# Two graph network layers with row normalisation over a dense adjacency matrix

A Trainium2 kernel in raw Bass, and a series of changes to it. Each change is traced through the code, then its result is given.

The schedule lists fit `NB = 8` row blocks of 512, so `HB = 4`. SyncE streams 512 x 512 chunks of the adjacency matrix into a ring of six slots; ScalarE rounds each chunk into `hi`, VectorE writes the remainder into `lo` over the same bytes as `raw`, and TensorE multiplies both with split operands into PSUM banks. Columns below `LEAD` are summed side by side first; their sums pass through `turned` and `nat` to become `v`, then `o`, then the normalised first-layer rows, and the second layer repeats the pattern with the `z2` and `y` products before the store. Explicit semaphores order everything: `s_raw` counts landed loads per slot, `s_hi` and `s_lo` count the finished instructions of the split, `s_rel` counts released chunks in `rank` order, and `s_tz`, `s_n`, `s_os` and `s_nat` pass the turning buffers and banks between engines.

## The inputs

The reference program's inputs, by name, type and shape:

~~~text
x: float32 [4096, 128]
adj: float32 [4096, 4096]
L0_gnn_d_list: float32 [3, 4096]
L0_gnn_weight: float32 [128, 128]
L0_gnn_filt: float32 [3, 4096]
L0_gnn_bias: float32 [128]
L1_gnn_W_in: float32 [128, 128]
L1_gnn_W_out: float32 [128, 128]
~~~

## The kernel

This version passes the check below.

~~~python
from contextlib import ExitStack
import concourse.bass as bass
from concourse import mybir
F32 = mybir.dt.float32
F32R = mybir.dt.float32r
BF16 = mybir.dt.bfloat16
ALU = mybir.AluOpType
ACT = mybir.ActivationFunctionType
AX_X = mybir.AxisListType.X
P = 128
TPB = 4
BLK = P * TPB
RING = 6
EPS = 1e-5
LINE = 4 * BLK
WARM = 13
LEAD = 4
def graph_kernel(nc, x_b, adj_b, adjT_b, coef_t, W0, bias, W_in, W_out, ident_d, out):
    NB = adj_b.shape[0]
    NT = NB * TPB
    KD = coef_t.shape[2]
    HB = NB // 2
    lead = [(J, I) for J in range(NB - 2) for I in range(LEAD)]
    lead += [(J, I) for I in range(LEAD) for J in (NB - 2, NB - 1)]
    phase1 = lead + [((I + 1 + k) % NB, I) for I in range(LEAD, NB) for k in range(NB)]
    phase2 = []
    for I in range(NB - 2, -1, -1):
        both, alone = list(range(NB - 1, I, -1)), list(range(I + 1)) if I < LEAD else []
        while both or alone:
            if alone:
                phase2.append((alone.pop(0), I))
            if len(both) > 1 or not alone:
                phase2.append((both.pop(0), I))
    z2_rows = [[("z2", I, J) for J in range(HB, NB)] for I in range(NB)]
    y_rows = [[("y", J, I) for J in range(I + 1)] for I in range(NB)]
    rest = [("z2", I, J) for I in range(NB - 1, -1, -1) for J in range(HB)] + sum(z2_rows[:HB], [])
    for I in range(HB):
        rest += y_rows[I] + z2_rows[HB + I]
    rest += sum(y_rows[HB:], [])
    N1 = len(phase1)
    N2 = N1 + len(phase2)
    N4 = N2 + len(rest)
    chunks = phase1 + phase2 + [c[1:] for c in rest]
    is_z2 = [False] * N2 + [c[0] == "z2" for c in rest]
    last1 = [max(n for n in range(N1) if chunks[n][1] == I) for I in range(NB)]
    x_from = [min(n for n in range(N1) if chunks[n][0] == J) for J in range(NB)]
    HELD = [N1 - 4, N1 - 3, N1 - 2]
    first2 = {I: min(N1 + k for k, c in enumerate(phase2) if c[1] == I) for I in range(NB - 1)}
    last2 = {I: N1 + k for k, (J, I) in enumerate(phase2) if J == I + 1}
    last4 = [n for n in range(N2, N4) if not is_z2[n] and chunks[n][0] == chunks[n][1]]
    last_z2 = [max(n for n in range(N2, N4) if is_z2[n] and chunks[n][1] == J) for J in range(NB)]
    last_sum = [max(n for n in range(N2, N4) if is_z2[n] and chunks[n][0] // HB == k) for k in range(2)]
    w_out_at = {last_z2[J] + (3 + J - HB if J >= HB else 2): J for J in range(NB)}
    w_in_at = {last4[I] + 3: I for I in range(NB - 1)}
    assert not set(w_out_at) & set(w_in_at)
    NAT_H, NAT_Y = {}, {}
    for k, n in enumerate(sorted(list(w_out_at) + list(w_in_at))):
        if n in w_out_at:
            NAT_H[w_out_at[n]] = 2 * NB - LEAD + k
        else:
            NAT_Y[w_in_at[n]] = 2 * NB - LEAD + k
    NAT_Y[NB - 1] = 4 * NB - LEAD - 1
    both = [n for n in range(N1, N2) if chunks[n][0] > chunks[n][1]]
    y_behind, y_rest = {}, list(both)
    for n in range(N1 + 3, N2):
        y_behind[n] = [m for m in y_rest if m <= n - (2 if n >= N1 + 6 else 3)]
        y_rest = y_rest[len(y_behind[n]):]
    y_at = {m: n for n in y_behind for m in y_behind[n]}
    save_at = {I: y_at.get(last2[I], N2 + 1) + (2 if I > NB - 4 else 3) for I in range(NB - 1)}
    turn1 = {28: 0}
    for I in range(1, NB - 1):
        turn1[LEAD * NB + I if I < LEAD else last1[I] + 2] = I
    v_from = {n + 2: turn1[n] for n in turn1}
    v_from[N1 + 1] = NB - 1
    diag1 = {last1[I] + 4: I for I in range(LEAD, NB - 1)}
    def held(n):
        return chunks[n][1] >= LEAD and (chunks[n][0] == chunks[n][1] or n in HELD)
    rank = {}
    def ranked(n):
        rank[n] = len(rank) + 1
    for n in range(N1):
        if not held(n):
            ranked(n)
        if n in diag1:
            ranked(last1[diag1[n]])
    for n in HELD + [N1 - 1]:
        ranked(n)
    for n in range(N1, N2):
        if n not in both:
            ranked(n)
        for m in y_behind.get(n, []):
            ranked(m)
    for n in y_rest + list(range(N2, N4)):
        ranked(n)
    parts = [TPB if n == 0 else 2 if n < LEAD * NB else 1 for n in range(N4)]
    order = sorted(rank, key=rank.get)
    slot_of, landed, landings = [], [], [0] * RING
    for n in range(N4):
        slot = n if n < RING else slot_of[order[n - RING]]
        landings[slot] += 16
        slot_of.append(slot)
        landed.append(landings[slot])
    def with_sums(n):
        J, I = chunks[n]
        return J <= I and I >= LEAD if n < N1 else n < N2 or is_z2[n]
    hi_at, lo_at = [], []
    hi_count = lo_count = 0
    for n in range(N4):
        hi_at.append([hi_count + (t if n < LEAD * NB or with_sums(n) else 0) + 1 for t in range(TPB)])
        lo_at.append([lo_count + t * parts[n] // TPB + 1 for t in range(TPB)])
        hi_count, lo_count = hi_at[n][-1], lo_at[n][-1]
    NAT_O = NB
    def o_saved(I):
        return 2 * NB - 1 - LEAD - I
    with ExitStack() as ctx:
        def sb(name, shape, dt=F32):
            return ctx.enter_context(nc.sbuf_tensor(name, shape, dt))
        def pb(name, banks):
            return ctx.enter_context(nc.psum_tensor(name, [P, banks, BLK], F32))
        def sem(name):
            return ctx.enter_context(nc.semaphore(name))
        CHUNK = 4 * TPB * BLK
        ring_at = nc.sbuf_top // LINE * LINE - 2 * RING * CHUNK
        raw, lo, hi = [], [], []
        for r in range(RING):
            at = ring_at + 2 * r * CHUNK
            raw.append(nc.alloc_sbuf_tensor_at(f"raw{r}", [P, TPB, BLK], F32, offset=at))
            lo.append(nc.alloc_sbuf_tensor_at(f"lo{r}", [P, TPB, BLK], F32R, offset=at))
            hi.append(nc.alloc_sbuf_tensor_at(f"hi{r}", [P, TPB, BLK], F32R, offset=at + CHUNK))
        pair_at = -(-nc.sbuf_base // LINE) * LINE
        sb("unused", [P, (pair_at - nc.sbuf_base) // 32 * 8])
        x_hi = sb("x_hi", [P, NT, P], F32R)
        x_lo = sb("x_lo", [P, NT, P], F32R)
        v_hi = sb("v_hi", [P, NT, P], F32R)
        v_lo = sb("v_lo", [P, NT, P], F32R)
        rows = sb("rows", [P, NT, P])
        part = sb("part", [P, NB - 1, BLK])
        turned = sb("turned", [P, 2, BLK])
        last_z2_turned = sb("last_z2_turned", [P, BLK])
        w0 = sb("w0", [P, P])
        w_in = sb("w_in", [P, P])
        w_out = sb("w_out", [P, P])
        ident = sb("ident", [P, P])
        bias_b = sb("bias_b", [P, P])
        coef = sb("coef", [P, 2, KD, NT])
        ctmp = sb("ctmp", [P, KD, NT])
        scale = sb("scale", [P, NT])
        sums = sb("sums", [P, 2, NT, NB])
        deg = sb("deg", [P, 2, NT])
        dtmp = sb("dtmp", [P, 3, NT])
        eps = sb("eps", [P, 1])
        stats = sb("stats", [P, TPB, 6])
        mv = sb("mv", [P, 2, TPB, 2])
        std = sb("std", [P, 2, TPB])
        rstd = sb("rstd", [P, 2, TPB])
        newt = sb("newt", [P, TPB])
        shift = sb("shift", [P, 2, TPB])
        warm = sb("warm", [P, BLK], BF16)
        assert nc.sbuf_base <= ring_at
        accA = pb("accA", 2)
        accB = pb("accB", 2)
        nat = pb("nat", 2)
        accC = pb("accC", 2)
        z_acc = [accA[:, 0], accA[:, 1], accC[:, 0], accC[:, 1]][:LEAD]
        z_acc += [accA[:, I % 2] for I in range(LEAD, NB)]
        z2_acc = [accC[:, 0], accC[:, 1], accB[:, 1], accB[:, 0]]
        s_x = [sem(f"x_loaded{b}") for b in range(NB)]
        s_early = sem("w0_and_coef_loaded")
        s_small = sem("small_loaded")
        s_raw = [sem(f"raw_loaded{r}") for r in range(RING)]
        s_st = sem("out_stored")
        s_warm = sem("warm_ready")
        s_xhi = sem("x_hi_ready")
        s_hi = sem("hi_ready")
        s_pool = sem("pool_step")
        s_xlo = sem("x_lo_ready")
        s_sc = sem("scale_ready")
        s_tz = sem("turned_by_act")
        s_vhi = sem("v_hi_ready")
        s_ys = sem("y_part_saved")
        s_std = sem("deviation_ready")
        s_lh = sem("last_half_turned")
        s_out = sem("out_ready")
        s_x0 = sem("parts_of_x_block_0_ready")
        s_lo = sem("lo_ready")
        s_v = sem("v_ready")
        s_os = sem("o_taken")
        s_ty = sem("turned_y_ready")
        s_nat = sem("nat_read")
        s_x1 = sem("x1_ready")
        s_var = sem("variance_ready")
        s_rs = sem("scale_shift_ready")
        s_fin = sem("last_tiles_ready")
        s_hl = sem("last_z2_added")
        s_dve = sem("dve_step")
        s_rel = sem("chunks_released")
        s_z1 = sem("z_done")
        s_o = sem("o_done")
        s_n = sem("nat_filled")
        last_bank = [accB[:, 0], accB[:, 1], accC[:, 0], accC[:, 1]]
        early = [(w0[:], W0), (coef[:], coef_t)]
        small = [(ident[:], ident_d),
                 (bias_b[:], bias.rearrange("(a f) -> a f", a=1).broadcast_to([P, P])),
                 (w_out[:], W_out), (w_in[:], W_in)]
        block = ctx.enter_context(nc.Block())
        def block_of(I):
            return slice(TPB * I, TPB * I + TPB)
        def store(queue, I, tiles):
            lo_t, hi_t = TPB * I + tiles[0], TPB * I + tiles[-1] + 1
            queue.dma_start(out[P * lo_t:P * hi_t, :].rearrange("(t p) f -> p t f", p=P),
                            rows[:, lo_t:hi_t, :]).then_inc(s_st, 16)
        @block.sync
        def _(sp):
            def load(n):
                if n >= RING:
                    sp.wait_ge(s_rel, n - RING + 1)
                a, b = chunks[n]
                src = adj_b if is_z2[n] else adjT_b
                sp.dma_start(raw[slot_of[n]][:], src[a, b]).then_inc(s_raw[slot_of[n]], 16)
            def load_x(b):
                sp.dma_start(rows[:, block_of(b)], x_b[b]).then_inc(s_x[b], 16)
            load_x(0)
            for n in range(N4):
                for b in range(1, NB):
                    if n == x_from[b] - 1:
                        load_x(b)
                load(n)
                if 22 <= n < 22 + len(early):
                    dst, src = early[n - 22]
                    sp.dma_start(dst, src).then_inc(s_early, 16)
                if LEAD * NB + 4 <= n < LEAD * NB + 4 + len(small):
                    dst, src = small[n - LEAD * NB - 4]
                    sp.dma_start(dst, src).then_inc(s_small, 16)
                if n - 16 in last4:
                    r = last4.index(n - 16)
                    sp.wait_ge(s_out, r + 1)
                    store(sp, r, range(TPB))
            for r in range(NB - 1):
                if last4[r] + 16 >= N4:
                    sp.wait_ge(s_out, r + 1)
                    store(sp, r, range(TPB))
            sp.wait_ge(s_fin, 1)
            store(sp, NB - 1, range(0, 2))
            sp.wait_ge(s_st, 16 * (NB + 1))
        @block.scalar
        def _(act):
            def split(n):
                slot = slot_of[n]
                K, C = chunks[n]
                act.wait_ge(s_raw[slot], landed[n])
                if with_sums(n):
                    to = sums[:, 1 if is_z2[n] else 0]
                    for t in range(TPB):
                        nc.scalar.activation(hi[slot][:, t], raw[slot][:, t], ACT.Copy,
                                             accum_out=to[:, TPB * K + t, C:C + 1]).then_inc(s_hi, 1)
                elif n < LEAD * NB:
                    for t in range(TPB):
                        nc.scalar.activation(hi[slot][:, t], raw[slot][:, t], ACT.Copy).then_inc(s_hi, 1)
                else:
                    nc.scalar.activation(hi[slot][:], raw[slot][:], ACT.Copy).then_inc(s_hi, 1)
            def turn_z(I):
                if I < LEAD:
                    act.wait_ge(s_rel, rank[last1[I]])
                else:
                    act.wait_ge(s_z1, I - LEAD + 1)
                if I >= 2:
                    act.wait_ge(s_n, I - 1)
                nc.scalar.activation(turned[:, I % 2], z_acc[I], ACT.Copy).then_inc(s_tz, 1)
            def v_first(I):
                if I == 0:
                    act.wait_ge(s_sc, 1)
                act.wait_ge(s_n, I + 1)
                for t in range(TPB):
                    row = TPB * I + t
                    last = nc.scalar.activation(v_hi[:, row], nat[:, I % 2, P * t:P * t + P], ACT.Identity,
                                                scale=scale[:, row:row + 1])
                last.then_inc(s_vhi, 1)
            def turn_h(J):
                act.wait_ge(s_rel, rank[last_z2[J]])
                if NAT_H[J] < 2 * NB - LEAD + 2:
                    act.wait_ge(s_x1, NB)
                act.wait_ge(s_n, NAT_H[J] - 1)
                nc.scalar.activation(last_z2_turned[:] if J == NB - 1 else turned[:, NAT_H[J] % 2], z2_acc[J % HB],
                                     ACT.Copy).then_inc(s_tz, 1)
            def save_y(I):
                act.wait_ge(s_rel, rank[last2[I]])
                act.wait_ge(s_os, o_saved(I))
                nc.scalar.activation(part[:, I], accA[:, I % 2], ACT.Copy).then_inc(s_ys, 1)
            def deviation(k):
                act.wait_ge(s_var, k + 1)
                nc.scalar.activation(std[:, k % 2], mv[:, k % 2, :, 1], ACT.Sqrt,
                                     bias=eps[:, 0:1]).then_inc(s_std, 1)
            def put_out(k, r, tiles):
                act.wait_ge(s_rs, k - NB + 1)
                for t in tiles:
                    row = TPB * r + t
                    last = nc.scalar.activation(rows[:, row], rows[:, row], ACT.Identity,
                                                bias=shift[:, k % 2, t:t + 1], scale=rstd[:, k % 2, t:t + 1])
                last.then_inc(s_out, 1)
            def x_first(b):
                act.wait_ge(s_x[b], 16)
                nc.scalar.activation(x_hi[:, block_of(b)], rows[:, block_of(b)], ACT.Copy).then_inc(s_xhi, 1)
            for n in range(N4):
                for b in range(1, NB):
                    if n == x_from[b] - 1:
                        x_first(b)
                split(n)
                if n in turn1:
                    turn_z(turn1[n])
                if n == N1:
                    turn_z(NB - 1)
                if n in v_from:
                    v_first(v_from[n])
                for I in range(NB - 1, -1, -1):
                    if n == (N1 + 4 if I == NB - 1 else last2[I] + (5 if I == NB - 2 else 4)):
                        deviation(NB - 1 - I)
                for I in range(NB - 2, -1, -1):
                    if n == save_at[I]:
                        save_y(I)
                if n - 1 in w_out_at:
                    turn_h(w_out_at[n - 1])
                for r in range(NB - 1):
                    if n == last4[r] + 8:
                        deviation(NB + r)
                for r in range(NB - 1):
                    if n == min(last4[r] + 10, N4 - 1):
                        put_out(NB + r, r, range(TPB))
            act.wait_ge(s_rel, rank[N4 - 1])
            act.wait_ge(s_n, NAT_Y[NB - 1] - 1)
            for at in (slice(0, P), slice(P, 4 * P)):
                nc.scalar.activation(turned[:, 1, at], accA[:, 1, at], ACT.Copy).then_inc(s_lh, 1)
            deviation(2 * NB - 1)
            act.wait_ge(s_fin, 2)
            store(nc.scalar, NB - 1, range(2, 4))
        @block.gpsimd
        def _(pool):
            for b in range(1, NB):
                pool.wait_ge(s_xhi, b)
                nc.gpsimd.tensor_tensor(x_lo[:, block_of(b)], rows[:, block_of(b)], x_hi[:, block_of(b)],
                                        ALU.subtract).then_inc(s_xlo, 1)
            pool.wait_ge(s_early, 16 * len(early))
            nc.gpsimd.tensor_tensor(ctmp[:], coef[:, 0], coef[:, 1], ALU.mult).then_inc(s_pool, 1)
            pool.wait_ge(s_pool, 1)
            nc.gpsimd.tensor_tensor(ctmp[:], ctmp[:], coef[:, 0], ALU.mult).then_inc(s_pool, 1)
            pool.wait_ge(s_pool, 2)
            for k in range(1, KD):
                to = s_sc if k == KD - 1 else s_pool
                first = ctmp[:, 0] if k == 1 else scale[:]
                nc.gpsimd.tensor_tensor(scale[:], first, ctmp[:, k], ALU.add).then_inc(to, 1)
                if k < KD - 1:
                    pool.wait_ge(s_pool, k + 2)
        @block.vector
        def _(dve):
            steps = [0]
            def then(ins):
                steps[0] += 1
                ins.then_inc(s_dve, 1)
                dve.wait_ge(s_dve, steps[0])
            def low(n):
                slot = slot_of[n]
                size = TPB // parts[n]
                for k in range(parts[n]):
                    at = slice(size * k, size * (k + 1))
                    dve.wait_ge(s_hi, hi_at[n][size * (k + 1) - 1])
                    nc.vector.tensor_tensor(lo[slot][:, at], raw[slot][:, at], hi[slot][:, at],
                                            ALU.subtract).then_inc(s_lo, 1)
            def x_start():
                dve.wait_ge(s_x[0], 16)
                nc.vector.tensor_copy(x_hi[:, block_of(0)], rows[:, block_of(0)]).then_inc(s_x0, 1)
                dve.wait_ge(s_x0, 1)
                nc.vector.tensor_tensor(x_lo[:, block_of(0)], rows[:, block_of(0)], x_hi[:, block_of(0)],
                                        ALU.subtract).then_inc(s_x0, 1)
            def inverse(k, at):
                a, b, c = dtmp[:, 0, at], dtmp[:, 1, at], dtmp[:, 2, at]
                then(nc.vector.tensor_reduce(a, sums[:, k, at], AX_X, ALU.add))
                then(nc.vector.tensor_scalar(b, a, 0.0, None, ALU.is_gt))
                then(nc.vector.tensor_tensor(c, a, b, ALU.mult))
                then(nc.vector.tensor_scalar(b, b, -1.0, 1.0, ALU.mult, ALU.add))
                then(nc.vector.tensor_tensor(a, b, c, ALU.add))
                then(nc.vector.reciprocal(deg[:, k, at], a))
            def biased(b):
                if b == 0:
                    dve.wait_ge(s_small, 16 * len(small))
                dve.wait_ge(s_xlo, NB - 1)
                for t in range(TPB * b, TPB * b + TPB):
                    last = nc.vector.tensor_tensor(rows[:, t], rows[:, t], bias_b[:], ALU.add)
                then(last)
            def v_block(I):
                dve.wait_ge(s_vhi, I + 1)
                for t in range(TPB):
                    row = TPB * I + t
                    last = nc.vector.scalar_tensor_tensor(v_lo[:, row], nat[:, I % 2, P * t:P * t + P],
                                                          scale[:, row:row + 1], v_hi[:, row], ALU.mult, ALU.subtract)
                last.then_inc(s_v, 1)
            def o_part(I):
                dve.wait_ge(s_rel, rank[last1[I]])
                nc.vector.tensor_copy(part[:, I], accB[:, I % 2]).then_inc(s_os, 1)
            def o_sum(I):
                u = 2 * NB - 1 - I
                if I >= LEAD - 2:
                    dve.wait_ge(s_n, u - 1)
                if I == NB - 1:
                    dve.wait_ge(s_v, NB)
                    dve.wait_ge(s_rel, rank[N1 - 1])
                    nc.vector.tensor_copy(turned[:, u % 2], accB[:, I % 2]).then_inc(s_os, 1)
                    return
                dve.wait_ge(s_o, NB - 1 - I)
                if I < LEAD:
                    of = accB[:, I % 2].rearrange("p (t n) -> p t n", t=TPB)
                    to = turned[:, u % 2].rearrange("p (t f) -> p t f", t=TPB)
                    for a in range(0, P, 32):
                        for b in range(0, P, 32):
                            last = nc.vector.transpose(to[b:b + 32, :, a:a + 32], of[a:a + 32, :, b:b + 32])
                    last.then_inc(s_os, 1)
                    return
                dve.wait_ge(s_os, o_saved(I) - 1)
                nc.vector.tensor_tensor(turned[:, u % 2], accB[:, I % 2], part[:, I], ALU.add).then_inc(s_os, 1)
            def moments(k, I, tiles):
                for t in tiles:
                    last = nc.vector.bn_stats(stats[:, t], rows[:, TPB * I + t])
                then(last)
                for t in tiles:
                    last = nc.vector.bn_aggr(mv[:, k % 2, t], stats[:, t])
                last.then_inc(s_var, 1)
            def inverse_std(k):
                dve.wait_ge(s_std, k + 1)
                r, var, q = rstd[:, k % 2], mv[:, k % 2, :, 1], newt[:]
                then(nc.vector.reciprocal(r, std[:, k % 2]))
                then(nc.vector.scalar_tensor_tensor(q, var, EPS, r, ALU.add, ALU.mult))
                then(nc.vector.scalar_tensor_tensor(q, q, -0.5, r, ALU.mult, ALU.mult))
                then(nc.vector.scalar_tensor_tensor(r, q, 1.5, r, ALU.add, ALU.mult))
            def x1_block(I):
                k = NB - 1 - I
                if I < LEAD:
                    dve.wait_ge(s_os, o_saved(I))
                    then(nc.vector.tensor_tensor(rows[:, block_of(I)], rows[:, block_of(I)],
                                                 turned[:, (NB + k) % 2].rearrange("p (t f) -> p t f", t=TPB), ALU.add))
                else:
                    dve.wait_ge(s_n, NAT_O + k + 1)
                    nc.vector.tensor_tensor(rows[:, block_of(I)], nat[:, k % 2].rearrange("p (t f) -> p t f", t=TPB),
                                            rows[:, block_of(I)], ALU.add).then_inc(s_nat, 1)
                    dve.wait_ge(s_nat, k + 1)
                moments(k, I, range(TPB))
            def x1_parts(I):
                k = NB - 1 - I
                inverse_std(k)
                for t in range(TPB):
                    last = nc.vector.tensor_scalar(rows[:, TPB * I + t], rows[:, TPB * I + t], mv[:, k % 2, t, 0:1],
                                                   rstd[:, k % 2, t:t + 1], ALU.subtract, ALU.mult)
                then(last)
                then(nc.vector.tensor_copy(x_hi[:, block_of(I)], rows[:, block_of(I)]))
                nc.vector.tensor_tensor(x_lo[:, block_of(I)], rows[:, block_of(I)], x_hi[:, block_of(I)],
                                        ALU.subtract).then_inc(s_x1, 1)
            def h_tile(J, t, bank):
                row = TPB * J + t
                return nc.vector.scalar_tensor_tensor(rows[:, row], bank[:, P * t:P * t + P], deg[:, 0, row:row + 1],
                                                      rows[:, row], ALU.mult, ALU.add)
            def h_block(J):
                dve.wait_ge(s_n, NAT_H[J] + 1)
                dve.wait_ge(s_x1, NB)
                for t in range(2 if J == NB - 1 else TPB):
                    last = h_tile(J, t, nat[:, NAT_H[J] % 2])
                last.then_inc(s_nat, 1)
            def y_sum(r):
                dve.wait_ge(s_rel, rank[last4[r]])
                dve.wait_ge(s_n, NAT_Y[r] - 1)
                nc.vector.tensor_tensor(turned[:, NAT_Y[r] % 2], accA[:, r % 2], part[:, r], ALU.add).then_inc(s_ty, 1)
            def update(r, t, bank):
                row = TPB * r + t
                return nc.vector.scalar_tensor_tensor(rows[:, row], bank[:, P * t:P * t + P], deg[:, 1, row:row + 1],
                                                      rows[:, row], ALU.mult, ALU.add)
            def out_block(k, r):
                e = NAT_Y[r]
                if k >= NB + 2:
                    dve.wait_ge(s_out, k - NB - 1)
                dve.wait_ge(s_n, e + 1)
                for t in range(TPB):
                    last = update(r, t, nat[:, e % 2])
                last.then_inc(s_nat, 1)
                dve.wait_ge(s_nat, e + 1 - NB)
                moments(k, r, range(TPB))
            def out_scale(k):
                inverse_std(k)
                nc.vector.scalar_tensor_tensor(shift[:, k % 2], mv[:, k % 2, :, 0], -1.0, rstd[:, k % 2],
                                               ALU.mult, ALU.mult).then_inc(s_rs, 1)
            nc.vector.memset(warm[:], 0.0).then_inc(s_warm, 1)
            then(nc.vector.memset(eps[:], EPS))
            for n in range(N4):
                if n == 0:
                    x_start()
                low(n)
                if n in v_from and n < N1:
                    v_block(v_from[n])
                for I in range(NB - 1):
                    if n == last1[I] + 7 and I >= LEAD:
                        o_part(I)
                if n >= 44 and (n - 44) % 3 == 0 and (n - 44) // 3 < NB:
                    biased((n - 44) // 3)
                if n == N1:
                    v_block(NB - 1)
                if n == N1 + 2:
                    o_sum(NB - 1)
                if n == N1 + 3:
                    x1_block(NB - 1)
                    o_sum(NB - 2)
                    x1_parts(NB - 1)
                if n == N1 + 4:
                    x1_block(NB - 2)
                if n == N1 + 5:
                    x1_parts(NB - 2)
                for I in range(NB - 3, -1, -1):
                    if n == last2[I] + (3 if I == NB - 3 else 2):
                        o_sum(I)
                    if n == last2[I] + 4:
                        x1_block(I)
                        x1_parts(I)
                if n == N2:
                    inverse(0, slice(0, NT))
                if n - 3 in w_out_at:
                    h_block(w_out_at[n - 3])
                for k in range(2):
                    if n == last_sum[k] + 1:
                        inverse(1, slice(HB * TPB * k, HB * TPB * (k + 1)))
                for r in range(NB - 1):
                    if n == last4[r] + 8:
                        out_scale(NB + r)
                    if n == last4[r] + 6:
                        out_block(NB + r, r)
                    if n == last4[r] + 3:
                        y_sum(r)
            r = NB - 1
            k = NB + r
            dve.wait_ge(s_out, k - NB - 1)
            for t in (2, 3):
                dve.wait_ge(s_n, NAT_Y[r] + t - 1)
                last = h_tile(r, t, nat[:, t % 2])
            last.then_inc(s_hl, 1)
            for t in range(TPB):
                dve.wait_ge(s_n, NAT_Y[r] + 2 + t + 1)
                if t == 2:
                    dve.wait_ge(s_hl, 1)
                last = update(r, t, last_bank[t])
            then(last)
            moments(k, r, range(TPB))
            inverse_std(k)
            for t in range(TPB):
                row = TPB * r + t
                last = nc.vector.tensor_scalar(rows[:, row], rows[:, row], mv[:, k % 2, t, 0:1],
                                               rstd[:, k % 2, t:t + 1], ALU.subtract, ALU.mult)
                if t % 2:
                    last.then_inc(s_fin, 1)
        @block.tensor
        def _(pe):
            def by_hi(acc, r_hi, r_lo, K, n, t, first):
                h = hi[slot_of[n]]
                if t == 0 or hi_at[n][t] > hi_at[n][t - 1]:
                    pe.wait_ge(s_hi, hi_at[n][t])
                nc.tensor.matmul(acc, r_hi[:, TPB * K + t], h[:, t], start=(first and t == 0), stop=False)
                if n == 0 and t == 0:
                    pe.wait_ge(s_x0, 2)
                elif n in x_from and t == 0:
                    pe.wait_ge(s_xlo, K)
                nc.tensor.matmul(acc, r_lo[:, TPB * K + t], h[:, t], start=False, stop=False)
            def by_lo(acc, r_hi, K, n, t, last):
                if t == 0 or lo_at[n][t] > lo_at[n][t - 1]:
                    pe.wait_ge(s_lo, lo_at[n][t])
                return nc.tensor.matmul(acc, r_hi[:, TPB * K + t], lo[slot_of[n]][:, t], start=False,
                                        stop=(last and t == TPB - 1))
            def product(acc, r_hi, r_lo, K, n, first, last):
                for t in range(TPB):
                    by_hi(acc, r_hi, r_lo, K, n, t, first)
                for t in range(TPB):
                    mm = by_lo(acc, r_hi, K, n, t, last)
                return mm
            def lead_hi(n, t):
                J, I = chunks[n]
                by_hi(z_acc[I], x_hi, x_lo, J, n, t, J == 0)
            def lead_lo(n, t):
                J, I = chunks[n]
                mm = by_lo(z_acc[I], x_hi, J, n, t, n == last1[I])
                if t == TPB - 1:
                    mm.then_inc(s_rel, 1)
            def lead_product(n):
                for t in range(TPB):
                    lead_hi(n, t)
                    if n == 0 and t:
                        lead_lo(n, t - 1)
                    if n >= 2 and t < 2:
                        lead_lo(n - 1, t + 2)
                for t in range(TPB - 1 if n == 0 else 0, TPB if n in (0, LEAD * NB - 1) else 2):
                    lead_lo(n, t)
            def room(e):
                if 2 <= e < NB + 2:
                    pe.wait_ge(s_v, e - 1)
                elif e >= NB + 2:
                    pe.wait_ge(s_nat, e - NB - 1)
            def by_rows(e, of, w, tiles=range(TPB)):
                room(e)
                for t in tiles:
                    to = slice(P * t, P * t + P)
                    mm = nc.tensor.matmul(nat[:, e % 2, to], of[:, to], w[:], start=True, stop=True)
                mm.then_inc(s_n, 1)
            def transposes(e):
                room(e)
                for t in range(TPB):
                    to = slice(P * t, P * t + P)
                    mm = nc.tensor.transpose(nat[:, e % 2, to], turned[:, e % 2, to], ident[:])
                mm.then_inc(s_n, 1)
            def turn_z(I):
                pe.wait_ge(s_tz, I + 1)
                if I == 0:
                    pe.wait_ge(s_early, 16 * len(early))
                by_rows(I, turned[:, I % 2], w0)
            def turn_o(I):
                pe.wait_ge(s_os, o_saved(I))
                if I == NB - 1:
                    pe.wait_ge(s_small, 16 * len(small))
                transposes(NAT_O + NB - 1 - I)
            def o_product(n, first, last):
                J, I = chunks[n]
                pe.wait_ge(s_v, J + 1)
                return product(accB[:, I % 2], v_hi, v_lo, J, n, first, last)
            def o_first(n):
                J, I = chunks[n]
                if J == 0 and I >= LEAD + 2:
                    pe.wait_ge(s_os, I - LEAD - 1)
                return o_product(n, J == 0, J == I)
            def y_product(n):
                J, I = chunks[n]
                pe.wait_ge(s_x1, NB - J)
                if J == NB - 1:
                    pe.wait_ge(s_tz, NB)
                    if I <= NB - 4:
                        pe.wait_ge(s_ys, NB - 3 - I)
                product(accA[:, I % 2], x_hi, x_lo, J, n, J == NB - 1, J == I + 1).then_inc(s_rel, 1)
            pe.wait_ge(s_warm, 1)
            for _ in range(WARM):
                nc.tensor.matmul(accB[:, 0], warm[:, 0:P], warm[:], start=True, stop=True)
            for n in range(N1):
                J, I = chunks[n]
                if n == 0:
                    pe.wait_ge(s_x0, 1)
                elif n in x_from:
                    pe.wait_ge(s_xhi, J)
                if I < LEAD:
                    lead_product(n)
                else:
                    first = J == (I + 1) % NB
                    if first:
                        pe.wait_ge(s_tz, I - 1 if I - 2 >= LEAD else I % 2 + 1)
                    mm = product(z_acc[I], x_hi, x_lo, J, n, first, n == last1[I])
                    if J > I:
                        mm.then_inc(s_rel, 1)
                    elif J == I:
                        mm.then_inc(s_z1, 1)
                    elif n not in HELD:
                        o_first(n).then_inc(s_rel, 1)
                if n in turn1:
                    turn_z(turn1[n])
                if n in diag1:
                    o_first(last1[diag1[n]]).then_inc(s_rel, 1)
            o_first(HELD[0]).then_inc(s_rel, 1)
            turn_z(NB - 1)
            o_first(HELD[1]).then_inc(s_rel, 1)
            o_first(HELD[2]).then_inc(s_rel, 1)
            o_first(N1 - 1).then_inc(s_rel, 1)
            for n in range(N1, N2):
                J, I = chunks[n]
                if n == first2[I]:
                    pe.wait_ge(s_os, o_saved(I + 2))
                mm = o_product(n, n == first2[I], n == last2[I])
                if n == last2[I]:
                    mm.then_inc(s_o, 1)
                elif J <= I:
                    mm.then_inc(s_rel, 1)
                if n == N1:
                    turn_o(NB - 1)
                for m in y_behind.get(n, []):
                    y_product(m)
                if n == N1 + 3:
                    turn_o(NB - 2)
                for I in range(NB - 3, LEAD - 1, -1):
                    if n == last2[I] + (3 if I == NB - 3 else 2):
                        turn_o(I)
            for m in y_rest:
                y_product(m)
            for n in range(N2, N4):
                if is_z2[n]:
                    I, J = chunks[n]
                    pe.wait_ge(s_x1, NB - I)
                    first = I == (NB - 1 if J < HB else 0)
                    if first and J in (HB - 2, HB - 1):
                        pe.wait_ge(s_os, o_saved(HB - 1 - J))
                    elif first and J >= HB:
                        pe.wait_ge(s_tz, NB + J - HB + 1)
                    product(z2_acc[J % HB], x_hi, x_lo, I, n, first, n == last_z2[J]).then_inc(s_rel, 1)
                else:
                    J, I = chunks[n]
                    if J == 0 and I < 2:
                        pe.wait_ge(s_ys, NB - 1)
                    elif J == 0:
                        pe.wait_ge(s_ty, I - 1)
                    product(accA[:, I % 2], x_hi, x_lo, J, n, J == 0, J == I).then_inc(s_rel, 1)
                if n in w_out_at:
                    J = w_out_at[n]
                    pe.wait_ge(s_tz, NB + J + 1)
                    if J < NB - 1:
                        by_rows(NAT_H[J], turned[:, NAT_H[J] % 2], w_out)
                    else:
                        by_rows(NAT_H[J], last_z2_turned, w_out, range(2))
                if n in w_in_at:
                    I = w_in_at[n]
                    pe.wait_ge(s_ty, I + 1)
                    by_rows(NAT_Y[I], turned[:, NAT_Y[I] % 2], w_in)
            pe.wait_ge(s_nat, NAT_Y[NB - 1] - NB)
            for t in (2, 3):
                to = slice(P * t, P * t + P)
                nc.tensor.matmul(nat[:, t % 2, to], last_z2_turned[:, to], w_out[:], start=True, stop=True).then_inc(s_n, 1)
            for t in range(TPB):
                to = slice(P * t, P * t + P)
                pe.wait_ge(s_lh, 1 if t == 0 else 2)
                nc.tensor.matmul(last_bank[t][:, to], turned[:, 1, to], w_in[:], start=True,
                                 stop=True).then_inc(s_n, 1)
def kernel(x, adj, L0_gnn_d_list, L0_gnn_weight, L0_gnn_filt, L0_gnn_bias, L1_gnn_W_in, L1_gnn_W_out):
    import numpy as np
    import concourse.bacc as bacc
    from concourse import mybir
    from concourse.bass_utils import run_bass_kernel_spmd
    x, adj = np.asarray(x), np.asarray(adj)
    N, F = x.shape
    NB, NT = N // BLK, N // P
    levels = [np.asarray(a).reshape(-1, NT, P).transpose(2, 0, 1) for a in (L0_gnn_d_list, L0_gnn_filt)]
    arrays = {
        "x_b": x.reshape(NB, TPB, P, F).transpose(0, 2, 1, 3),
        "adj_b": adj.reshape(NB, TPB, P, NB, BLK).transpose(0, 3, 2, 1, 4),
        "adjT_b": adj.reshape(NB, BLK, NB, TPB, P).transpose(2, 0, 4, 3, 1),
        "coef_t": np.stack(levels, axis=1),
        "W0": np.asarray(L0_gnn_weight),
        "bias": np.asarray(L0_gnn_bias),
        "W_in": np.asarray(L1_gnn_W_in),
        "W_out": np.asarray(L1_gnn_W_out),
        "ident": np.eye(P, dtype=np.float32),
    }
    nc = bacc.Bacc("TRN2", target_bir_lowering=False, num_devices=1)
    named, args = {}, []
    for name, a in arrays.items():
        named[f"in_{name}"] = np.ascontiguousarray(a)
        args.append(nc.dram_tensor(f"in_{name}", a.shape, mybir.dt.from_np(a.dtype), kind="ExternalInput").ap())
    args.append(nc.dram_tensor("out", (N, F), mybir.dt.float32, kind="ExternalOutput").ap())
    graph_kernel(nc, *args)
    return run_bass_kernel_spmd(nc, [named], core_ids=[0]).results[0]["out"]
~~~

## The check

Each version is built for the chip and then run in the instruction-level simulator with its race detector on. The run must end, and the outputs must be finite and agree with the reference within bounds. A version can fail by a data race (a PSUM bank conflict among them), a semaphore race, a deadlock, NaN or inf, wrong values, a read of memory that it has not written, or a refusal by the build. The simulator fills memory that was never written with NaN and refuses most reads of bytes that still belong to an earlier tile.

## Change 1, to the kernel above

~~~diff
--- before.py
+++ after.py
@@ -14,7 +14,7 @@
 EPS = 1e-5
 LINE = 4 * BLK
 WARM = 13
-LEAD = 4
+LEAD = 5
 def graph_kernel(nc, x_b, adj_b, adjT_b, coef_t, W0, bias, W_in, W_out, ident_d, out):
     NB = adj_b.shape[0]
     NT = NB * TPB
@@ -67,9 +67,9 @@
         y_rest = y_rest[len(y_behind[n]):]
     y_at = {m: n for n in y_behind for m in y_behind[n]}
     save_at = {I: y_at.get(last2[I], N2 + 1) + (2 if I > NB - 4 else 3) for I in range(NB - 1)}
-    turn1 = {28: 0}
+    turn1 = {LEAD * NB - 4: 0}
     for I in range(1, NB - 1):
-        turn1[LEAD * NB + I if I < LEAD else last1[I] + 2] = I
+        turn1[LEAD * (NB - 1) + 4 + I if I < LEAD else last1[I] + 2] = I
     v_from = {n + 2: turn1[n] for n in turn1}
     v_from[N1 + 1] = NB - 1
     diag1 = {last1[I] + 4: I for I in range(LEAD, NB - 1)}
@@ -161,8 +161,8 @@
         accB = pb("accB", 2)
         nat = pb("nat", 2)
         accC = pb("accC", 2)
-        z_acc = [accA[:, 0], accA[:, 1], accC[:, 0], accC[:, 1]][:LEAD]
-        z_acc += [accA[:, I % 2] for I in range(LEAD, NB)]
+        z_acc = [accA[:, 0], accA[:, 1], accC[:, 0], accC[:, 1], accB[:, 0], accB[:, 1]][:LEAD]
+        z_acc += [accA[:, (I - LEAD) % 2] for I in range(LEAD, NB)]
         z2_acc = [accC[:, 0], accC[:, 1], accB[:, 1], accB[:, 0]]
         s_x = [sem(f"x_loaded{b}") for b in range(NB)]
         s_early = sem("w0_and_coef_loaded")
@@ -228,8 +228,8 @@
                 if 22 <= n < 22 + len(early):
                     dst, src = early[n - 22]
                     sp.dma_start(dst, src).then_inc(s_early, 16)
-                if LEAD * NB + 4 <= n < LEAD * NB + 4 + len(small):
-                    dst, src = small[n - LEAD * NB - 4]
+                if LEAD * NB <= n < LEAD * NB + len(small):
+                    dst, src = small[n - LEAD * NB]
                     sp.dma_start(dst, src).then_inc(s_small, 16)
                 if n - 16 in last4:
                     r = last4.index(n - 16)
@@ -647,7 +647,7 @@
                 else:
                     first = J == (I + 1) % NB
                     if first:
-                        pe.wait_ge(s_tz, I - 1 if I - 2 >= LEAD else I % 2 + 1)
+                        pe.wait_ge(s_tz, I - 1 if I - 2 >= LEAD else I - LEAD + 1)
                     mm = product(z_acc[I], x_hi, x_lo, J, n, first, n == last1[I])
                     if J > I:
                         mm.then_inc(s_rel, 1)
~~~

The change leads with five columns instead of four, putting the fifth column's sums in `accB[:, 0]` and renumbering the turns, small loads and `z_acc` banks that follow from it. Two things are to be checked: whether `turn_z(4)` has read `accB[:, 0]` before `o_first` overwrites it, and whether every write to a half of `turned`, `turned[:, 1]` at the end included, follows its previous reader.

With `NB = 8`, chunks 4, 9, 14, 19, 24, 29, 38 and 39 sum column 4 in `accB[:, 0]`. ACT's `turn_z(4)`, after `split(43)`, waits for `rank[last1[4]]` = 40, reads the bank and raises `s_tz` to 5. Column 5's `o_first` uses `accB[:, 1]`; the first into `accB[:, 0]` is column 6's, at chunk 49. TensorE's own `turn_z(4)`, after chunk 43, has waited for `s_tz` >= 5, so the read is over.

The `nat` products are numbered e = 0 to 25, and each adds one to `s_n`. Writers of half e % 2 wait for `s_n` >= e - 1, which covers product e - 2. `o_sum(2)`, `o_sum(1)` and `o_sum(0)` follow `x1_block` readers on their own engine, closed by `then`; e = 11 and 12 wait for `s_x1` >= 8.

The last `turned[:, 1]` writes ask `s_n` >= 25, while e = 25, `NAT_Y[6]`, reads that half. They also wait for `rank[N4 - 1]`. That product is issued five chunks before chunk `N4 - 1`, and the Trainium skill's TensorE page has matmuls complete in program order.

Verdict: it passes the check.

Result: the version passed the check.

## Change 2, to the kernel above

~~~diff
--- before.py
+++ after.py
@@ -13,9 +13,9 @@
 RING = 6
 EPS = 1e-5
 LINE = 4 * BLK
-WARM = 13
+WARM = 16
 LEAD = 4
-def graph_kernel(nc, x_b, adj_b, adjT_b, coef_t, W0, bias, W_in, W_out, ident_d, out):
+def graph_kernel(nc, x_t, adj_b, adjT_b, coef_t, W0, bias, W_in, W_out, ident_d, out):
     NB = adj_b.shape[0]
     NT = NB * TPB
     KD = coef_t.shape[2]
@@ -97,7 +97,7 @@
     slot_of, landed, landings = [], [], [0] * RING
     for n in range(N4):
         slot = n if n < RING else slot_of[order[n - RING]]
-        landings[slot] += 16
+        landings[slot] += 16 if n else 0
         slot_of.append(slot)
         landed.append(landings[slot])
     def with_sums(n):
@@ -167,6 +167,7 @@
         s_x = [sem(f"x_loaded{b}") for b in range(NB)]
         s_early = sem("w0_and_coef_loaded")
         s_small = sem("small_loaded")
+        s_piece = [sem(f"first_chunk_half_loaded{h}") for h in range(2)]
         s_raw = [sem(f"raw_loaded{r}") for r in range(RING)]
         s_st = sem("out_stored")
         s_warm = sem("warm_ready")
@@ -209,6 +210,10 @@
             lo_t, hi_t = TPB * I + tiles[0], TPB * I + tiles[-1] + 1
             queue.dma_start(out[P * lo_t:P * hi_t, :].rearrange("(t p) f -> p t f", p=P),
                             rows[:, lo_t:hi_t, :]).then_inc(s_st, 16)
+        def load_half(queue, h):
+            J, I = chunks[0]
+            at = slice(2 * h, 2 * h + 2)
+            queue.dma_start(raw[0][:, at], adjT_b[J, I, :, at]).then_inc(s_piece[h], 16)
         @block.sync
         def _(sp):
             def load(n):
@@ -218,13 +223,16 @@
                 src = adj_b if is_z2[n] else adjT_b
                 sp.dma_start(raw[slot_of[n]][:], src[a, b]).then_inc(s_raw[slot_of[n]], 16)
             def load_x(b):
-                sp.dma_start(rows[:, block_of(b)], x_b[b]).then_inc(s_x[b], 16)
+                sp.dma_start(rows[:, block_of(b)], x_t[:, block_of(b)]).then_inc(s_x[b], 16)
             load_x(0)
             for n in range(N4):
                 for b in range(1, NB):
                     if n == x_from[b] - 1:
                         load_x(b)
-                load(n)
+                if n == 0:
+                    load_half(sp, 0)
+                else:
+                    load(n)
                 if 22 <= n < 22 + len(early):
                     dst, src = early[n - 22]
                     sp.dma_start(dst, src).then_inc(s_early, 16)
@@ -247,7 +255,8 @@
             def split(n):
                 slot = slot_of[n]
                 K, C = chunks[n]
-                act.wait_ge(s_raw[slot], landed[n])
+                if n:
+                    act.wait_ge(s_raw[slot], landed[n])
                 if with_sums(n):
                     to = sums[:, 1 if is_z2[n] else 0]
                     for t in range(TPB):
@@ -255,6 +264,8 @@
                                              accum_out=to[:, TPB * K + t, C:C + 1]).then_inc(s_hi, 1)
                 elif n < LEAD * NB:
                     for t in range(TPB):
+                        if n == 0:
+                            act.wait_ge(s_piece[t // 2], 16)
                         nc.scalar.activation(hi[slot][:, t], raw[slot][:, t], ACT.Copy).then_inc(s_hi, 1)
                 else:
                     nc.scalar.activation(hi[slot][:], raw[slot][:], ACT.Copy).then_inc(s_hi, 1)
@@ -300,6 +311,7 @@
             def x_first(b):
                 act.wait_ge(s_x[b], 16)
                 nc.scalar.activation(x_hi[:, block_of(b)], rows[:, block_of(b)], ACT.Copy).then_inc(s_xhi, 1)
+            load_half(nc.scalar, 1)
             for n in range(N4):
                 for b in range(1, NB):
                     if n == x_from[b] - 1:
@@ -642,19 +654,16 @@
                     pe.wait_ge(s_x0, 1)
                 elif n in x_from:
                     pe.wait_ge(s_xhi, J)
-                if I < LEAD:
-                    lead_product(n)
-                else:
-                    first = J == (I + 1) % NB
-                    if first:
-                        pe.wait_ge(s_tz, I - 1 if I - 2 >= LEAD else I % 2 + 1)
-                    mm = product(z_acc[I], x_hi, x_lo, J, n, first, n == last1[I])
-                    if J > I:
-                        mm.then_inc(s_rel, 1)
-                    elif J == I:
-                        mm.then_inc(s_z1, 1)
-                    elif n not in HELD:
-                        o_first(n).then_inc(s_rel, 1)
+                first = J == ((I + 1) % NB if I >= LEAD else 0)
+                if first and I >= LEAD:
+                    pe.wait_ge(s_tz, I - 1 if I - 2 >= LEAD else I % 2 + 1)
+                mm = product(z_acc[I], x_hi, x_lo, J, n, first, n == last1[I])
+                if I < LEAD or J > I:
+                    mm.then_inc(s_rel, 1)
+                elif J == I:
+                    mm.then_inc(s_z1, 1)
+                elif n not in HELD:
+                    o_first(n).then_inc(s_rel, 1)
                 if n in turn1:
                     turn_z(turn1[n])
                 if n in diag1:
@@ -731,7 +740,7 @@
     NB, NT = N // BLK, N // P
     levels = [np.asarray(a).reshape(-1, NT, P).transpose(2, 0, 1) for a in (L0_gnn_d_list, L0_gnn_filt)]
     arrays = {
-        "x_b": x.reshape(NB, TPB, P, F).transpose(0, 2, 1, 3),
+        "x_t": x.reshape(NT, P, F).transpose(1, 0, 2),
         "adj_b": adj.reshape(NB, TPB, P, NB, BLK).transpose(0, 3, 2, 1, 4),
         "adjT_b": adj.reshape(NB, BLK, NB, TPB, P).transpose(2, 0, 4, 3, 1),
         "coef_t": np.stack(levels, axis=1),
~~~

The change loads chunk 0 as two halves from two queues under `s_piece`, lays `x` out as `x_t`, lengthens the warm-up and replaces `lead_product` with `product`. Two things are to be checked: whether `landed[n]` for each later chunk in slot 0 matches what `s_raw[0]` reaches when that chunk lands, and whether `s_rel` rises in `rank` order, only after a chunk's last matmul.

Chunk 6 is the first to reuse slot 0, since `order[0]` is 0. Chunk 0 adds nothing to `landings[0]`, so `landed[6]` is 16. The two `load_half` transfers raise only `s_piece`, so `load(6)` gives `s_raw[0]` its first 16; every later load in the slot adds 16 to count and semaphore alike. A load waits for the release of its slot's previous chunk, so the 16 that completes each value is that chunk's own. Chunk 0 is ordered by `act.wait_ge(s_piece[t // 2], 16)`, and `x_t[:, block_of(b)]` delivers the same `[P, TPB, F]` block as `x_b[b]`.

`product` issues four `by_hi` pairs, then four `by_lo`, and returns the last matmul. Where `I < LEAD or J > I` that matmul raises `s_rel`. Of the rest, where `J < I` the later `o_first` raises it, and a diagonal chunk raises `s_z1`, then `s_rel` when `diag1` or the tail runs its `o_first`. `ranked` walks this same sequence, ending phase 1 with `HELD + [N1 - 1]`. TensorE matmuls complete in program order, by the Trainium skill's TensorE page, so each count means its chunk's last reader has finished.

Verdict: it passes the check.

Result: the version passed the check.

## Change 3, to the kernel above

~~~diff
--- before.py
+++ after.py
@@ -97,7 +97,7 @@
     slot_of, landed, landings = [], [], [0] * RING
     for n in range(N4):
         slot = n if n < RING else slot_of[order[n - RING]]
-        landings[slot] += 16
+        landings[slot] += 16 if n else 0
         slot_of.append(slot)
         landed.append(landings[slot])
     def with_sums(n):
~~~

The change makes chunk 0 add nothing to `landings`, so that `landed` for chunk 0 and for every later chunk in its slot is 16 lower. Two things are to be checked: whether `split(0)` reads `raw[0]` only after `load(0)` has filled it, and whether each later chunk in slot 0 waits for a value of `s_raw[0]` that only its own load can complete.

`landings[slot] += 16 if n else 0` leaves `landings[0]` at 0, so `landed[0]` is 0. `split(0)` is ACT's first work, because the earliest `x_first` runs at `x_from[1] - 1` = 3. Its `act.wait_ge(s_raw[slot], landed[n])` asks `s_raw[0]` for 0, a value an untouched semaphore already holds. `nc.scalar.activation(hi[slot][:, t], raw[slot][:, t], ACT.Copy)` for tile 0 follows at once. The only writer of `raw[0]` so far is `load(0)`, which SP issues behind `load_x(0)`, and the Trainium skill's DMA page puts the first byte of such a transfer about 0.6 µs after issue. No other line holds ACT, so tile 0 of `raw[0]` is read before anything has written it.

Slot 0 is next used by chunk 6, whose `landed[6]` is now 16. `load(0)` alone raises `s_raw[0]` to 16, so `split(6)` can pass before `load(6)` has landed, and chunk 12 with 32 is one load early in the same way. That is a second fault. ACT executes in order and meets `split(0)` first, so the kernel breaks on the unwritten bytes of `raw[0]`.

Verdict: it reads memory that it has not written, or goes out of bounds.

Result: the version read memory that it had not written, or went out of bounds.

~~~text
RuntimeError: Attempt to read data for sbuf tensor raw0_49 (id: 6) accessed memory that's uninitialized
~~~

## Change 4, on top of change 2

~~~diff
--- before.py
+++ after.py
@@ -236,8 +236,8 @@
                 if 22 <= n < 22 + len(early):
                     dst, src = early[n - 22]
                     sp.dma_start(dst, src).then_inc(s_early, 16)
-                if LEAD * NB + 4 <= n < LEAD * NB + 4 + len(small):
-                    dst, src = small[n - LEAD * NB - 4]
+                if LEAD * NB <= n < LEAD * NB + len(small):
+                    dst, src = small[n - LEAD * NB]
                     sp.dma_start(dst, src).then_inc(s_small, 16)
                 if n - 16 in last4:
                     r = last4.index(n - 16)
@@ -255,8 +255,7 @@
             def split(n):
                 slot = slot_of[n]
                 K, C = chunks[n]
-                if n:
-                    act.wait_ge(s_raw[slot], landed[n])
+                act.wait_ge(s_raw[slot], landed[n])
                 if with_sums(n):
                     to = sums[:, 1 if is_z2[n] else 0]
                     for t in range(TPB):
@@ -563,44 +562,30 @@
                     last.then_inc(s_fin, 1)
         @block.tensor
         def _(pe):
-            def by_hi(acc, r_hi, r_lo, K, n, t, first):
-                h = hi[slot_of[n]]
-                if t == 0 or hi_at[n][t] > hi_at[n][t - 1]:
-                    pe.wait_ge(s_hi, hi_at[n][t])
-                nc.tensor.matmul(acc, r_hi[:, TPB * K + t], h[:, t], start=(first and t == 0), stop=False)
-                if n == 0 and t == 0:
-                    pe.wait_ge(s_x0, 2)
-                elif n in x_from and t == 0:
-                    pe.wait_ge(s_xlo, K)
-                nc.tensor.matmul(acc, r_lo[:, TPB * K + t], h[:, t], start=False, stop=False)
-            def by_lo(acc, r_hi, K, n, t, last):
-                if t == 0 or lo_at[n][t] > lo_at[n][t - 1]:
-                    pe.wait_ge(s_lo, lo_at[n][t])
-                return nc.tensor.matmul(acc, r_hi[:, TPB * K + t], lo[slot_of[n]][:, t], start=False,
-                                        stop=(last and t == TPB - 1))
             def product(acc, r_hi, r_lo, K, n, first, last):
+                h, l = hi[slot_of[n]], lo[slot_of[n]]
+                def by_hi(t):
+                    if t == 0 or hi_at[n][t] > hi_at[n][t - 1]:
+                        pe.wait_ge(s_hi, hi_at[n][t])
+                    nc.tensor.matmul(acc, r_hi[:, TPB * K + t], h[:, t], start=(first and t == 0), stop=False)
+                    if n == 0 and t == 0:
+                        pe.wait_ge(s_x0, 2)
+                    elif n in x_from and t == 0:
+                        pe.wait_ge(s_xlo, K)
+                    nc.tensor.matmul(acc, r_lo[:, TPB * K + t], h[:, t], start=False, stop=False)
+                def by_lo(t):
+                    if t == 0 or lo_at[n][t] > lo_at[n][t - 1]:
+                        pe.wait_ge(s_lo, lo_at[n][t])
+                    return nc.tensor.matmul(acc, r_hi[:, TPB * K + t], l[:, t], start=False,
+                                            stop=(last and t == TPB - 1))
+                early = n == 0
                 for t in range(TPB):
-                    by_hi(acc, r_hi, r_lo, K, n, t, first)
-                for t in range(TPB):
-                    mm = by_lo(acc, r_hi, K, n, t, last)
+                    by_hi(t)
+                    if early and t:
+                        by_lo(t - 1)
+                for t in range(TPB - 1 if early else 0, TPB):
+                    mm = by_lo(t)
                 return mm
-            def lead_hi(n, t):
-                J, I = chunks[n]
-                by_hi(z_acc[I], x_hi, x_lo, J, n, t, J == 0)
-            def lead_lo(n, t):
-                J, I = chunks[n]
-                mm = by_lo(z_acc[I], x_hi, J, n, t, n == last1[I])
-                if t == TPB - 1:
-                    mm.then_inc(s_rel, 1)
-            def lead_product(n):
-                for t in range(TPB):
-                    lead_hi(n, t)
-                    if n == 0 and t:
-                        lead_lo(n, t - 1)
-                    if n >= 2 and t < 2:
-                        lead_lo(n - 1, t + 2)
-                for t in range(TPB - 1 if n == 0 else 0, TPB if n in (0, LEAD * NB - 1) else 2):
-                    lead_lo(n, t)
             def room(e):
                 if 2 <= e < NB + 2:
                     pe.wait_ge(s_v, e - 1)
~~~

The change issues the small loads four chunks sooner, makes `split` wait on `s_raw` for chunk 0 too, and folds the matmul helpers into `product`, which interleaves low parts for chunk 0. Two things are to be checked: whether `split(0)` reads each half of `raw[0]` only after its `s_piece` wait, and whether `product` issues every low part once, after its `s_lo` wait and before `s_rel`.

`landed[0]` is 0 in the version it starts from, so the restored `act.wait_ge(s_raw[slot], landed[n])` lets chunk 0 through at once. The tile loop still runs `act.wait_ge(s_piece[t // 2], 16)` when `n == 0`: tiles 0 and 1 wait for the half SP loads, tiles 2 and 3 for the half ACT loads, and each semaphore receives one transfer's 16. Every read of `raw[0]` by ACT therefore follows its half. VectorE reads tile t only after `s_hi` reaches t + 1. The small loads move to chunks 32 to 35, and `biased` first waits for all 64 of `s_small` at chunk 44.

For chunk 0, `product` issues `by_hi(0)`, `by_hi(1)`, `by_lo(0)`, `by_hi(2)`, `by_lo(1)`, `by_hi(3)`, `by_lo(2)`, and the closing loop from `TPB - 1` adds `by_lo(3)`. Any other chunk issues four high pairs and then `by_lo(0)` to `by_lo(3)`. Each low part appears once. `lo_at[0]` is 1, 2, 3, 4, so every low tile of chunk 0 waits for its own subtraction; with two parts the waits fall at t = 0 and 2. The returned matmul is `by_lo(3)`, which carries `s_rel` wherever that product releases its chunk, chunk 0 included.

Verdict: it passes the check.

Result: the version passed the check.
